# A change to a kernel

A Trainium2 kernel in Tile for eight cores. Each change is traced through the code before it is run; then its result is given, and at the end why.

## The inputs

From the reference program:

~~~python
kernel_name = 'mk_adaln_d1_jaxref_r4_8b40f5'
~~~

The reference program's inputs, by name, type and shape, before any split over the cores:

~~~text
L0_attn_x: bfloat16 [4, 1024, 256]
L0_attn_Wq: bfloat16 [256, 256]
L0_attn_bq: bfloat16 [256]
L0_attn_Wk: bfloat16 [256, 256]
L0_attn_bk: bfloat16 [256]
L0_attn_Wv: bfloat16 [256, 256]
L0_attn_bv: bfloat16 [256]
L0_ffn_gate_w: bfloat16 [256, 8]
L0_ffn_dense_1_w: bfloat16 [8, 1024, 256]
L0_ffn_dense_1_b: bfloat16 [8, 1024]
L0_ffn_dense_2_w: bfloat16 [8, 256, 512]
L0_ffn_dense_2_b: bfloat16 [8, 256]
L0_c: bfloat16 [4, 256]
L0_wmod: bfloat16 [256, 1536]
~~~

## The kernel

This version passes the check below. Lines that stand in the diff are not repeated here, as marked.

~~~python
import numpy as np
# ... lines 2 to 7 stand in the diff
U16 = mybir.dt.uint16
U32 = mybir.dt.uint32
I32 = mybir.dt.int32
A = mybir.ActivationFunctionType
OP = mybir.AluOpType
# ... lines 13 to 19 stand in the diff
        "L0_attn_x": (("core_a", "core_b"), "hbm", None),
        "L0_c": (("core_a", "core_b"), None),
        "L0_ffn_dense_1_w": ("core_a", ("core_b", "hbm"), None),
        "L0_ffn_dense_2_w": ("core_a", None, ("core_b", "hbm")),
    }
def _bf_consts():
    e = np.arange(256)
    f = np.arange(129)
    ang = 2 * np.pi * np.outer(e, f) / 256.0
    Fm = np.zeros((256, 260))
    Fm[:, 0:129] = np.cos(ang)
    Fm[:, 129] = np.cos(ang[:, 1])
    Fm[:, 130:259] = -np.sin(ang)
    Fm[:, 130] = 0.0
    Fm[:, 258] = 0.0
    Fm[:, 259] = -np.sin(ang[:, 1])
    d = np.arange(256)
    IA = 2 * np.cos(2 * np.pi * np.outer(np.arange(128), d) / 256.0)
    IA[0] = 1.0
    IB = -2 * np.sin(2 * np.pi * np.outer(np.arange(128), d) / 256.0)
# ... lines 40 to 108 stand in the diff
        nc.sync.dma_start(out=w2[:], in_=ins["L0_ffn_dense_2_w"][:, :, :].rearrange("e (t p) f -> p e t f", p=128))
# ... lines 110 to 134 stand in the diff
        nc.vector.memset(eps5[:], 1e-5)
        eps8 = cp.tile([128, 1], F32, name="eps8")
        nc.vector.memset(eps8[:], 1e-8)
        tiny = cp.tile([128, 1], F32, name="tiny")
        nc.vector.memset(tiny[:], 1e-19)
        st1 = cp.tile([128, 4, 6], F32, name="st1")
        mv1 = cp.tile([128, 4, 2], F32, name="mv1")
        for t in range(4):
            nc.vector.bn_stats(out=st1[:, t], in_=xt[:, t])
        for t in range(4):
            nc.vector.bn_aggr(out=mv1[:, t], in_=st1[:, t])
        def rstd_of(mv, n, nm):
            l = wp.tile([128, n], F32, name="lnv" + nm)
            r = cp.tile([128, n], F32, name="rstd" + nm)
# ... lines 149 to 160 stand in the diff
        nc.vector.tensor_copy(out=b1c[:], in_=rp2[:, :, 12:44])
        b1v = cp.tile([128, 32], F32, name="b1v")
        nc.vector.tensor_scalar(out=b1v[:], in0=b1c[:, 1], scalar1=1.0, scalar2=None, op0=OP.add)
        sc = cp.tile([128, 2], BF, name="sc")
        scn = cp.tile([128, 2], F32, name="scn")
        sce = cp.tile([128, 2], F32, name="sce")
        nc.vector.tensor_scalar(out=scn[:], in0=rT[:, :, 3], scalar1=-1.0, scalar2=80.0, op0=OP.mult, op1=OP.min)
        nc.scalar.activation(sce[:], scn[:], A.Exp)
        nc.vector.tensor_scalar(out=sce[:], in0=sce[:], scalar1=1.0, scalar2=None, op0=OP.add)
        nc.vector.reciprocal(out=scn[:], in_=sce[:])
        nc.vector.tensor_tensor(out=sc[:], in0=scn[:], in1=rT[:, :, 3], op=OP.mult)
        rstd1 = rstd_of(mv1[:, :, 1], 4, "a")
        xn = cp.tile([128, 4, 256], BF, name="xn")
        for t in range(4):
            nc.vector.tensor_scalar(out=xn[:, t], in0=xt[:, t], scalar1=mv1[:, t, 0:1], scalar2=rstd1[:, t:t + 1],
                                    op0=OP.subtract, op1=OP.mult)
        Aw = cp.tile([128, 3, 2, 260], BF, name="Aw")
        for j in range(3):
            for dt in range(2):
                pa = bank([128, 260])
                for k in range(2):
                    nc.tensor.matmul(pa, lhsT=wq[:, j, k, 128 * dt:128 * dt + 128], rhs=Fm[:, k], start=k == 0, stop=k == 1)
                if (j + dt) % 2:
                    nc.scalar.copy(Aw[:, j, dt], pa)
                else:
# ... lines 186 to 197 stand in the diff
                        nc.tensor.matmul(pmn[:, 2 * i + dt:2 * i + dt + 1],
                                         lhsT=wm[:, k, 256 * ch + 128 * dt:256 * ch + 128 * dt + 128],
                                         rhs=sc[:, k:k + 1], start=k == 0, stop=k == 1)
            m = cp.tile([128, len(chunks), 2], F32, name="mod" + nm)
            nc.vector.tensor_copy(out=m[:], in_=pmn.rearrange("p (a b) -> p a b", b=2))
            return m
        m1 = modcols([0, 1], "a")
# ... lines 205 to 211 stand in the diff
        nc.vector.tensor_scalar(out=hT[:, 0], in0=pt[:, 0], scalar1=ca1[:, 0:1], scalar2=m1[:, 0, 0:1], op0=OP.mult, op1=OP.add)
        nc.scalar.activation(hT[:, 1], pt[:, 1], A.Identity, bias=m1[:, 0, 1:2], scale=ca1[:, 1:2])
# ... lines 214 to 220 stand in the diff
                    nc.tensor.transpose(pw[:, o:o + 128], w1[:, i, g, 128 * dt:128 * dt + 128], ident)
            for t in range(2):
                nc.tensor.transpose(pw[:, 512 + 128 * t:640 + 128 * t], w2[:, i, t], ident)
            nc.vector.tensor_copy(out=wsend[:, i, 0:512], in_=pw[:, 0:512])
            nc.scalar.mul(wsend[:, i, 512:768], pw[:, 512:768], 1.0 / 1.702)
        for i in range(4):
            wtrans(i)
        def wgather(i):
            with tc.collective(replica_groups=CORES, shared_outs=[wr[:, i]], sems=1) as cc:
                (recv,) = cc.sems
                inc = cc.remote_dma_broadcast_einops(wr[:, i], wsend[:, i], remote_sem=recv, repeat="R p f -> S p R f")
                cc.wait_inc(recv, inc, acquire=[wr[:, i]])
        wgather(0)
        qh = cp.tile([128, 4, 2, 130], BF, name="qh")
        X = cp.tile([128, 4, 2, 130], BF, name="X")
        for t in range(4):
            z = wp.tile([128, 3, 260], BF, name="z")
            for j in range(3):
                pz = bank([128, 260])
                for dt in range(2):
                    nc.tensor.matmul(pz, lhsT=hT[:, dt, 128 * t:128 * t + 128], rhs=Aw[:, j, dt], start=dt == 0, stop=False)
                nc.tensor.matmul(pz, lhsT=ones[0:1, :], rhs=brow[0:1, j], start=False, stop=True)
                nc.scalar.copy(z[:, j], pz)
            sq = wp.tile([128, 3, 260], BF, name="sq")
            nc.vector.tensor_tensor(out=sq[:], in0=z[:], in1=z[:], op=OP.mult)
            m2 = wp.tile([128, 3, 130], BF, name="m2")
            nc.vector.tensor_tensor(out=m2[:], in0=sq[:, :, 0:130], in1=sq[:, :, 130:260], op=OP.add)
            lm = wp.tile([128, 3, 130], F32, name="lm")
            nc.scalar.activation(lm[:], m2[:], A.Ln, bias=tiny[:])
            mg = wp.tile([128, 3, 130], F32, name="mg")
            nc.scalar.activation(mg[:], lm[:], A.Exp, scale=0.5)
            u = wp.tile([128, 3, 130], F32, name="u")
            nc.scalar.activation(u[:], mg[:], A.Ln, bias=eps8[:])
            nc.vector.tensor_tensor(out=u[:, 1], in0=u[:, 1], in1=u[:, 2], op=OP.add)
            r = wp.tile([128, 2, 130], BF, name="r")
            nc.scalar.activation(r[:], u[:, 0:2], A.Exp, scale=-1.0)
            zz = z[:].rearrange("p j (h f) -> p j h f", h=2)
            nc.vector.tensor_tensor(out=qh[:, t], in0=zz[:, 0], in1=r[:, 0:1].broadcast_to([128, 2, 130]), op=OP.mult)
            kn = wp.tile([128, 2, 130], BF, name="kn")
            nc.vector.tensor_tensor(out=kn[:], in0=zz[:, 1], in1=r[:, 1:2].broadcast_to([128, 2, 130]), op=OP.mult)
            t1 = wp.tile([128, 2, 130], BF, name="t1")
            t2 = wp.tile([128, 2, 130], BF, name="t2")
            nc.vector.tensor_tensor(out=t1[:], in0=kn[:], in1=zz[:, 2, 0:1].broadcast_to([128, 2, 130]), op=OP.mult)
            nc.vector.tensor_tensor(out=t2[:], in0=kn[:], in1=zz[:, 2, 1:2].broadcast_to([128, 2, 130]), op=OP.mult)
# ... lines 265 to 271 stand in the diff
        nc.vector.tensor_copy(out=ex[:, 0], in_=pe)
        nc.vector.tensor_tensor(out=ex[:, 1], in0=pe, in1=ex[:, 0], op=OP.subtract)
        exr = cp.tile([8, 520], BF, name="exr")
        with tc.collective(replica_groups=CORES, shared_outs=[exr[:]], sems=1) as cc:
            (recv,) = cc.sems
            inc = cc.remote_dma_broadcast_einops(exr[:], ex[:].rearrange("p a f -> p (a f)"), remote_sem=recv,
                                                 repeat="R p f -> S (R p) f")
            cc.wait_inc(recv, inc, acquire=[exr[:]])
        for i in range(1, 4):
            wgather(i)
        m2c = modcols([3, 4, 5], "b")
        cb1 = cp.tile([128, 2], F32, name="cb1")
        nc.vector.tensor_scalar(out=cb1[:], in0=m2c[:, 1], scalar1=1.0, scalar2=None, op0=OP.add)
        def gclamp(out, g, shape, nm):
            s = cp.tile(shape, F32, name="gs" + nm)
            a = cp.tile(shape, F32, name="ga" + nm)
            nc.vector.tensor_scalar(out=s[:], in0=g, scalar1=0.0, scalar2=2.0, op0=OP.is_ge, op1=OP.mult)
            nc.vector.scalar_tensor_tensor(out=a[:], in0=s[:], scalar=-1.0, in1=g, op0=OP.add, op1=OP.mult)
            nc.vector.tensor_scalar(out=a[:], in0=a[:], scalar1=0.25, scalar2=None, op0=OP.max)
            nc.vector.scalar_tensor_tensor(out=out, in0=s[:], scalar=-1.0, in1=a[:], op0=OP.add, op1=OP.mult)
        gbc = cp.tile([128, 2], F32, name="gbc")
# ... lines 293 to 299 stand in the diff
        gclamp(gar[:], pga, [128, 256], "a")
        IFg = cp.tile([128, 2, 256], BF, name="IFg")
# ... lines 302 to 309 stand in the diff
            for tt in range(t):
                nc.tensor.matmul(S, lhsT=ones[:], rhs=Xf[:, tt], start=False, stop=False)
            nc.tensor.matmul(S, lhsT=pm[:], rhs=exr[:, 0:260], start=False, stop=False)
            nc.tensor.matmul(S, lhsT=pm[:], rhs=exr[:, 260:520], start=False, stop=True)
            sb = wp.tile([128, 2, 130], BF, name="sb")
            nc.scalar.copy(sb[:], S.rearrange("p (h f) -> p h f", h=2))
            t1 = wp.tile([128, 2, 130], BF, name="t1")
            t2 = wp.tile([128, 2, 130], BF, name="t2")
            nc.vector.tensor_tensor(out=t1[:], in0=sb[:], in1=qh[:, t, 0:1].broadcast_to([128, 2, 130]), op=OP.mult)
            nc.vector.tensor_tensor(out=t2[:], in0=sb[:], in1=qh[:, t, 1:2].broadcast_to([128, 2, 130]), op=OP.mult)
            Y = wp.tile([128, 2, 130], BF, name="Y")
# ... lines 321 to 332 stand in the diff
            st2 = wp.tile([128, 6], F32, name="st2")
            nc.vector.bn_stats(out=st2[:], in_=po)
            mv2 = wp.tile([128, 2], F32, name="mv2")
# ... lines 336 to 357 stand in the diff
        ed = cp.tile([128, 4], F32, name="ed")
        nc.scalar.activation(ed[:], dv[:], A.Exp)
# ... lines 360 to 435 stand in the diff
                pg = bank([128, 2, C])
                pv = bank([128, 2, C])
                for g, pb in ((0, pg), (1, pv)):
                    for jj in range(2):
# ... lines 440 to 446 stand in the diff
                    nc.vector.tensor_scalar(out=vsb[:, j], in0=pv[:, jj], scalar1=b1v[:, 4 * e + j:4 * e + j + 1], scalar2=10.0,
                                            op0=OP.add, op1=OP.min)
            nc.vector.tensor_scalar(out=gsb[:], in0=gsb[:], scalar1=9.0, scalar2=None, op0=OP.min)
            ssb = wp.tile([128, 4, C], BF, name="ssb")
# ... lines 451 to 480 stand in the diff
~~~

## The check

Each version is built for the chip and then run in the instruction-level simulator with its race detector on. The run must end, and the outputs must be finite and agree with the reference within bounds. A version can fail by a data race, a semaphore race, a deadlock, NaN or inf, wrong values, a read of memory that it has not written, or a refusal by the build. The simulator fills memory that was never written with NaN and refuses most reads of bytes that still belong to an earlier tile. Tile gives a tile its slot at its first write; tiles of one tag take their slots in the order in which the code first writes them, while other ready work may be reordered; a deadlock over slots is found when the kernel is built. The race detector takes semaphore waits and drains, with what follows from them, as order. Queue order serves between TensorE's matmuls and transposes, except in the row-tile case below; on another engine it does not order a compute instruction's write after an earlier compute instruction's read, whatever the distance. It also counts as data races, when nothing orders them, two engines on one PSUM bank and 32-partition quadrant, reads included; two matmuls from different row tiles of one tiling mode into one bank and quadrant; and two Pool instructions in which different Q7 cores both read or both write the same 16 partitions, the cores being counted from each operand's start partition. A wait on an engine's compute instruction covers its earlier compute instructions. Most reads of SBUF or PSUM bytes last written under another tensor's name are refused, padding included.

## Change 1, to the kernel above

~~~diff
--- before.py
+++ after.py
@@ -2,6 +2,7 @@
 import ml_dtypes
 from concourse import mybir
 import concourse.bass as bass
+from concourse.libnrt import ArmIdentity, PhysicalAddress, get_dma_mask_from_physical
 BF = mybir.dt.bfloat16
 F32 = mybir.dt.float32
 F16 = mybir.dt.float16
@@ -13,7 +14,7 @@
 AX = mybir.AxisListType
 C = 168
 NS = 8 * C
-NJ = NS // 16
+GROUPS = [[0, 1, 2, 3, 4], [5, 6, 7]]
 CORES = [list(range(8))]
 def input_shard_spec():
     return {
@@ -40,69 +41,80 @@
     IB[0] = (-1.0) ** d
     IF = np.stack([IA, IB]) / 256.0
     p = np.arange(128)
-    ident = np.eye(128)
     tri = (p[:, None] <= p[None, :]).astype(float)
     tris = (p[:, None] < p[None, :]).astype(float)
-    parts = [
-        Fm.reshape(2, 128, 260).transpose(1, 0, 2).reshape(128, 520),
-        ident,
-        tri,
-        tris,
-        IF.transpose(1, 0, 2).reshape(128, 512),
-    ]
-    return np.concatenate(parts, axis=1).astype(ml_dtypes.bfloat16)
+    io = np.tile(1.0 + np.arange(C)[None, :], (128, 1))
+    rest = np.concatenate([np.eye(128), tri, tris, IF.transpose(1, 0, 2).reshape(128, 512), io], axis=1)
+    return (Fm.reshape(2, 128, 260).transpose(1, 0, 2).reshape(128, 520).astype(ml_dtypes.bfloat16),
+            rest.astype(ml_dtypes.bfloat16))
 def _h_consts():
     p = np.arange(128)
     b16 = (p[:, None] % 16 == p[None, :] % 16).astype(float)
     oj = (p[:, None] // 16 == np.arange(8)[None, :]).astype(float)
-    io16 = np.tile(np.arange(128)[None, :] % 16, (128, 1))
-    io84 = np.tile(np.arange(NJ)[None, :], (128, 1))
-    tok = p[:, None] + 128 * np.arange(4)[None, :]
-    return np.concatenate([b16, oj, io16, io84, tok], axis=1).astype(np.float16)
+    return np.concatenate([b16, oj], axis=1).astype(np.float16)
 def _f_consts():
-    io8 = np.tile(np.arange(8)[None, :], (128, 1))
-    ce = np.tile((C * np.arange(8) - NS)[None, :], (128, 4))
-    return np.concatenate([io8, ce], axis=1).astype(np.float32)
+    io8 = np.arange(8)
+    ce = np.zeros((2, 8))
+    inn = np.zeros((2, 8))
+    zz = np.zeros((2, 8))
+    for g, es in enumerate(GROUPS):
+        for i, e in enumerate(es):
+            ce[g, e] = i * C - len(es) * C
+            inn[g, e] = 1.0
+        zz[g] = len(es) * C
+    row = np.concatenate([io8, ce.reshape(-1), inn.reshape(-1), zz.reshape(-1)])
+    return np.tile(row[None, :], (128, 1)).astype(np.float32)
 def _pm_consts():
     t = np.zeros((8, 8, 128))
     for r in range(8):
         if r % 2 == 1:
             t[r, r - 1, :] = 1.0
     return t.reshape(64, 128).astype(ml_dtypes.bfloat16)
+def _route(arm):
+    base = int(arm) // 8 * 8
+    phys = {ArmIdentity(base + j, n=256).logical % 8: (base + j) % 128 for j in range(8)}
+    rank = arm.logical % 8
+    dst = PhysicalAddress.from_phys(phys[0], node_id=arm.node_id_4)
+    if rank == 0:
+        return rank, dst, [bin(get_dma_mask_from_physical(phys[r], phys[0])).count("1") for r in range(1, 8)]
+    return rank, dst, get_dma_mask_from_physical(phys[rank], phys[0])
 def kernel(tc, ins, outs):
     nc = tc.nc
     x = ins["L0_attn_x"]
     with (
         tc.sbuf_pool(name="const", bufs=1) as cp,
         tc.sbuf_pool(name="work", bufs=2) as wp,
-        tc.psum_pool(name="ps", bufs=8) as ps,
+        tc.psum_pool(name="ps", bufs=1) as ps,
     ):
-        def bank(shape, dt=F32):
+        nbuf = {"A": 4, "B": 2, "C": 2}
+        def bank(shape, dt=F32, tag="A"):
             n = int(np.prod(shape[1:]))
-            t = ps.tile([128, 512 if dt == F32 else 1024], dt, name="bank", tag="bank")
+            t = ps.tile([128, 512 if dt == F32 else 1024], dt, name="bank" + tag, tag="bank" + tag, bufs=nbuf[tag])
             v = t[:shape[0], :n]
             if len(shape) == 3:
                 v = v.rearrange("p (a b) -> p a b", a=shape[1])
             return v
         nc.scalar.preload_act_table_set("natural_log_exp_and_others")
         pid = nc.sync.partition_id()
-        cb = cp.tile([128, 520 + 384 + 512], BF, name="cb")
-        cbd = nc.inline_tensor(_bf_consts(), name="cbd")
+        c0, c1 = _bf_consts()
         xt = cp.tile([128, 4, 256], BF, name="xt")
         nc.sync.dma_start(out=xt[:], in_=x[0].rearrange("(t p) d -> p t d", p=128))
-        nc.scalar.dma_start(out=cb[:], in_=cbd[:])
+        cF = cp.tile([128, 520], BF, name="cF")
+        nc.scalar.dma_start(out=cF[:], in_=nc.inline_tensor(c0, name="cFd")[:])
+        wq = cp.tile([128, 3, 2, 256], BF, name="wq")
+        for i, n in enumerate(["Wq", "Wk", "Wv"]):
+            (nc.sync, nc.scalar, nc.sync)[i].dma_start(out=wq[:, i], in_=ins["L0_attn_" + n][:, :].rearrange("(k p) d -> p k d", p=128))
         rows = cp.tile([44, 256], BF, name="rows")
         for i, n in enumerate(["bq", "bk", "bv"]):
             nc.scalar.dma_start(out=rows[i:i + 1, :], in_=ins["L0_attn_" + n][None, :])
         nc.scalar.dma_start(out=rows[3:4, :], in_=ins["L0_c"][:, :])
-        nc.scalar.dma_start(out=rows[4:12, :], in_=ins["L0_ffn_dense_2_b"][:, :])
-        nc.scalar.dma_start(out=rows[12:44, :], in_=ins["L0_ffn_dense_1_b"][:, :].rearrange("e (j c) -> (e j) c", c=256))
-        wq = cp.tile([128, 3, 2, 256], BF, name="wq")
-        for i, n in enumerate(["Wq", "Wk", "Wv"]):
-            nc.sync.dma_start(out=wq[:, i], in_=ins["L0_attn_" + n][:, :].rearrange("(k p) d -> p k d", p=128))
+        cb = cp.tile([128, 384 + 512 + C], BF, name="cb")
+        nc.sync.dma_start(out=cb[:], in_=nc.inline_tensor(c1, name="cbd")[:])
         wm = cp.tile([128, 2, 1536], BF, name="wm")
         wmv = ins["L0_wmod"][:, :].rearrange("(k p) m -> p k m", p=128)
         nc.sync.dma_start(out=wm[:, :, 0:512], in_=wmv[:, :, 0:512])
+        nc.scalar.dma_start(out=rows[4:12, :], in_=ins["L0_ffn_dense_2_b"][:, :])
+        nc.scalar.dma_start(out=rows[12:44, :], in_=ins["L0_ffn_dense_1_b"][:, :].rearrange("e (j c) -> (e j) c", c=256))
         w1 = cp.tile([128, 4, 2, 256], BF, name="w1")
         nc.sync.dma_start(out=w1[:], in_=ins["L0_ffn_dense_1_w"][:, :, :].rearrange("e (f g) d -> f e g d", g=2))
         w2 = cp.tile([128, 4, 2, 128], BF, name="w2")
@@ -110,25 +122,25 @@
         nc.sync.dma_start(out=wm[:, :, 512:1536], in_=wmv[:, :, 512:1536])
         gw = cp.tile([128, 2, 8], BF, name="gw")
         nc.scalar.dma_start(out=gw[:], in_=ins["L0_ffn_gate_w"][:, :].rearrange("(t p) e -> p t e", p=128))
-        hc = cp.tile([128, 128 + 8 + 128 + NJ + 4], F16, name="hc")
+        hc = cp.tile([128, 136], F16, name="hc")
         nc.scalar.dma_start(out=hc[:], in_=nc.inline_tensor(_h_consts(), name="hcd")[:])
-        fc = cp.tile([128, 40], F32, name="fc")
+        fc = cp.tile([128, 56], F32, name="fc")
         nc.scalar.dma_start(out=fc[:], in_=nc.inline_tensor(_f_consts(), name="fcd")[:])
         pm = cp.tile([8, 128], BF, name="pm")
         pmd = nc.inline_tensor(_pm_consts(), name="pmd")
         nc.sync.dma_start(out=pm[:], in_=pmd[bass.ds(pid * 8, 8), :])
-        Fm = cb[:, 0:520].rearrange("p (k f) -> p k f", k=2)
-        ident = cb[:, 520:648]
-        tri = cb[:, 648:776]
-        tris = cb[:, 776:904]
-        IFc = cb[:, 904:1416].rearrange("p (k f) -> p k f", k=2)
+        Fm = cF[:].rearrange("p (k f) -> p k f", k=2)
+        ident = cb[:, 0:128]
+        tri = cb[:, 128:256]
+        tris = cb[:, 256:384]
+        IFc = cb[:, 384:896].rearrange("p (k f) -> p k f", k=2)
+        iota1 = cb[:, 896:896 + C]
         b16 = hc[:, 0:128]
         oj = hc[:, 128:136]
-        io16 = hc[:, 136:264]
-        io84 = hc[:, 264:264 + NJ]
-        tokid = hc[:, 264 + NJ:268 + NJ]
         io8 = fc[:, 0:8]
-        ce = fc[:, 8:40].rearrange("p (t e) -> p t e", t=4)
+        ceg = fc[:, 8:24].rearrange("p (g e) -> p g e", g=2)
+        ing = fc[:, 24:40].rearrange("p (g e) -> p g e", g=2)
+        zg = fc[:, 40:56].rearrange("p (g e) -> p g e", g=2)
         ones = cp.tile([128, 128], BF, name="ones")
         nc.vector.memset(ones[:], 1.0)
         eps5 = cp.tile([128, 1], F32, name="eps5")
@@ -149,12 +161,12 @@
             nc.scalar.activation(l[:], mv, A.Ln, bias=eps5[:])
             nc.scalar.activation(r[:], l[:], A.Exp, scale=-0.5)
             return r
-        rp = bank([128, 24], BF)
+        rp = bank([128, 24], BF, tag="C")
         for k in range(2):
             nc.tensor.transpose(rp[:, 12 * k:12 * k + 12], rows[0:12, 128 * k:128 * k + 128], ident[0:12, 0:12])
         rT = cp.tile([128, 2, 12], BF, name="rT")
         nc.vector.tensor_copy(out=rT[:], in_=rp.rearrange("p (k a) -> p k a", k=2))
-        rp2 = bank([128, 2, 44], BF)
+        rp2 = bank([128, 2, 44], BF, tag="C")
         for g in range(2):
             nc.tensor.transpose(rp2[:, g], rows[0:44, g:256:2], ident[0:44, 0:44])
         b1c = cp.tile([128, 2, 32], F32, name="b1c")
@@ -186,12 +198,12 @@
                     nc.vector.tensor_copy(out=Aw[:, j, dt], in_=pa)
         brow = cp.tile([1, 3, 260], BF, name="brow")
         for j in range(3):
-            pb = bank([1, 260])
+            pb = bank([1, 260], tag="C")
             for k in range(2):
                 nc.tensor.matmul(pb, lhsT=rT[:, k, j:j + 1], rhs=Fm[:, k], start=k == 0, stop=k == 1)
             nc.scalar.copy(brow[:, j], pb)
         def modcols(chunks, nm):
-            pmn = bank([128, 2 * len(chunks)])
+            pmn = bank([128, 2 * len(chunks)], tag="B")
             for i, ch in enumerate(chunks):
                 for dt in range(2):
                     for k in range(2):
@@ -205,7 +217,7 @@
         ca1 = cp.tile([128, 2], F32, name="ca1")
         nc.vector.tensor_scalar(out=ca1[:], in0=m1[:, 1], scalar1=1.0, scalar2=None, op0=OP.add)
         hT = cp.tile([128, 2, 512], BF, name="hT")
-        pt = bank([128, 2, 512], BF)
+        pt = bank([128, 2, 512], BF, tag="B")
         for t in range(4):
             for dt in range(2):
                 nc.tensor.transpose(pt[:, dt, 128 * t:128 * t + 128], xn[:, t, 128 * dt:128 * dt + 128], ident)
@@ -214,7 +226,7 @@
         wsend = cp.tile([128, 4, 768], BF, name="wsend")
         wr = cp.tile([128, 4, 8, 768], BF, name="wr")
         def wtrans(i):
-            pw = bank([128, 768], BF)
+            pw = bank([128, 768], BF, tag="C")
             for dt in range(2):
                 for g in range(2):
                     o = (dt * 2 + g) * 128
@@ -265,7 +277,7 @@
             nc.vector.tensor_tensor(out=X[:, t, 0], in0=t1[:, 0], in1=t2[:, 1], op=OP.subtract)
             nc.vector.tensor_tensor(out=X[:, t, 1], in0=t1[:, 1], in1=t2[:, 0], op=OP.add)
         Xf = X[:].rearrange("p t h f -> p t (h f)")
-        pe = bank([1, 260])
+        pe = bank([1, 260], tag="B")
         for t in range(4):
             nc.tensor.matmul(pe, lhsT=ones[:, 0:1], rhs=Xf[:, t], start=t == 0, stop=t == 3)
         ex = cp.tile([1, 2, 260], BF, name="ex")
@@ -293,7 +305,7 @@
         gclamp(gbc[:], m2c[:, 2], [128, 2], "b")
         b2c = cp.tile([128, 2, 8], F32, name="b2c")
         nc.vector.tensor_copy(out=b2c[:], in_=rT[:, :, 4:12])
-        pga = bank([128, 256])
+        pga = bank([128, 256], tag="B")
         for k in range(2):
             nc.tensor.matmul(pga, lhsT=sc[:, k:k + 1].broadcast_to([128, 128]), rhs=wm[:, k, 512:768], start=k == 0, stop=k == 1)
         gar = cp.tile([128, 256], F32, name="gar")
@@ -302,8 +314,13 @@
         for k in range(2):
             nc.vector.tensor_tensor(out=IFg[:, k], in0=IFc[:, k], in1=gar[:], op=OP.mult)
         x2 = cp.tile([128, 4, 256], F32, name="x2")
-        h2T = cp.tile([128, 512, 2], BF, name="h2T")
-        gts = cp.tile([128, 4, 8], F32, name="gts")
+        xn2 = cp.tile([128, 4, 256], BF, name="xn2")
+        oh = cp.tile([128, 2, 4, 8], F32, name="oh")
+        mk = cp.tile([128, 4, 8], BF, name="mk")
+        v8 = cp.tile([128, 4, 8], F32, name="v8")
+        i8 = cp.tile([128, 4, 8], U32, name="i8")
+        pos = cp.tile([128, 4, 8], F32, name="pos")
+        D = cp.tile([128, 4, 8, C], BF, name="D")
         for t in range(4):
             S = bank([128, 260])
             nc.tensor.matmul(S, lhsT=tri, rhs=Xf[:, t], start=True, stop=False)
@@ -321,12 +338,12 @@
             nc.vector.tensor_tensor(out=Y[:, 0], in0=t1[:, 0], in1=t2[:, 1], op=OP.add)
             nc.vector.tensor_tensor(out=Y[:, 1], in0=t1[:, 1], in1=t2[:, 0], op=OP.subtract)
             nc.vector.tensor_copy(out=Y[:, 1, 0:1], in_=Y[:, 0, 128:129])
-            py = bank([128, 2, 128], BF)
+            py = bank([128, 2, 128], BF, tag="C")
             for k in range(2):
                 nc.tensor.transpose(py[:, k], Y[:, k, 0:128], ident)
             YT = wp.tile([128, 2, 128], BF, name="YT")
             nc.scalar.copy(YT[:], py)
-            po = bank([128, 256])
+            po = bank([128, 256], tag="B")
             nc.tensor.matmul(po, lhsT=ident, rhs=xt[:, t], start=True, stop=False)
             for k in range(2):
                 nc.tensor.matmul(po, lhsT=YT[:, k], rhs=IFg[:, k], start=False, stop=k == 1)
@@ -336,22 +353,33 @@
             nc.vector.bn_aggr(out=mv2[:], in_=st2[:])
             nc.scalar.copy(x2[:, t], po)
             r2 = rstd_of(mv2[:, 1:2], 1, "b%d" % t)
-            xn2 = wp.tile([128, 256], BF, name="xn2")
-            nc.vector.tensor_scalar(out=xn2[:], in0=po, scalar1=mv2[:, 0:1], scalar2=r2[:], op0=OP.subtract, op1=OP.mult)
-            ph = bank([128, 2, 128], BF)
-            for k in range(2):
-                nc.tensor.transpose(ph[:, k], xn2[:, 128 * k:128 * k + 128], ident)
-            for k in range(2):
-                nc.vector.tensor_scalar(out=h2T[:, 128 * t:128 * t + 128, k], in0=ph[:, k], scalar1=cb1[:, k:k + 1],
-                                        scalar2=m2c[:, 0, k:k + 1], op0=OP.mult, op1=OP.add)
+            nc.vector.tensor_scalar(out=xn2[:, t], in0=po, scalar1=mv2[:, 0:1], scalar2=r2[:], op0=OP.subtract, op1=OP.mult)
+            ph = bank([128, 2, 128], BF, tag="C")
+            for k in range(2):
+                nc.tensor.transpose(ph[:, k], xn2[:, t, 128 * k:128 * k + 128], ident)
+            h2T = wp.tile([128, 2, 128], BF, name="h2T")
+            nc.vector.tensor_scalar(out=h2T[:, 0], in0=ph[:, 0], scalar1=cb1[:, 0:1], scalar2=m2c[:, 0, 0:1], op0=OP.mult, op1=OP.add)
+            nc.scalar.activation(h2T[:, 1], ph[:, 1], A.Identity, bias=m2c[:, 0, 1:2], scale=cb1[:, 1:2])
             pg = bank([128, 8])
             for k in range(2):
-                nc.tensor.matmul(pg, lhsT=h2T[:, 128 * t:128 * t + 128, k], rhs=gw[:, k], start=k == 0, stop=k == 1)
-            nc.scalar.copy(gts[:, t], pg)
-        v8 = cp.tile([128, 4, 8], F32, name="v8")
-        i8 = cp.tile([128, 4, 8], U32, name="i8")
-        for t in range(4):
-            nc.vector.max_with_indices(out_max=v8[:, t], out_indices=i8[:, t], in_=gts[:, t])
+                nc.tensor.matmul(pg, lhsT=h2T[:, k], rhs=gw[:, k], start=k == 0, stop=k == 1)
+            gts = wp.tile([128, 8], F32, name="gts")
+            nc.vector.tensor_copy(out=gts[:], in_=pg)
+            nc.vector.max_with_indices(out_max=v8[:, t], out_indices=i8[:, t], in_=gts[:])
+            idf = wp.tile([128, 2], F32, name="idf")
+            nc.vector.tensor_copy(out=idf[:], in_=i8[:, t, 0:2])
+            for k in range(2):
+                nc.vector.tensor_scalar(out=oh[:, k, t], in0=io8, scalar1=idf[:, k:k + 1], scalar2=None, op0=OP.is_equal)
+            nc.vector.tensor_tensor(out=mk[:, t], in0=oh[:, 0, t], in1=oh[:, 1, t], op=OP.add)
+            pp = bank([128, 8])
+            nc.tensor.matmul(pp, lhsT=tris, rhs=mk[:, t], start=True, stop=t == 0)
+            for tt in range(t):
+                nc.tensor.matmul(pp, lhsT=ones[:], rhs=mk[:, tt], start=False, stop=tt == t - 1)
+            pq = wp.tile([128, 8], BF, name="pq")
+            nc.vector.scalar_tensor_tensor(out=pq[:], in0=pp, scalar=1.0, in1=mk[:, t], op0=OP.add, op1=OP.mult)
+            nc.scalar.copy(pos[:, t], pp)
+            nc.vector.tensor_tensor(out=D[:, t], in0=iota1[:, None, :].broadcast_to([128, 8, C]),
+                                    in1=pq[:, :, None].broadcast_to([128, 8, C]), op=OP.is_equal)
         wk = cp.tile([128, 2, 4], F32, name="wk")
         dv = cp.tile([128, 4], F32, name="dv")
         nc.vector.tensor_tensor(out=dv[:], in0=v8[:, :, 1], in1=v8[:, :, 0], op=OP.subtract)
@@ -360,76 +388,50 @@
         nc.vector.tensor_scalar(out=dv[:], in0=ed[:], scalar1=1.0, scalar2=None, op0=OP.add)
         nc.vector.reciprocal(out=wk[:, 0], in_=dv[:])
         nc.vector.tensor_tensor(out=wk[:, 1], in0=wk[:, 0], in1=ed[:], op=OP.mult)
-        idf = cp.tile([128, 4, 2], F32, name="idf")
-        nc.vector.tensor_copy(out=idf[:], in_=i8[:, :, 0:2])
-        oh = cp.tile([128, 2, 4, 8], BF, name="oh")
-        for k in range(2):
-            nc.vector.tensor_tensor(out=oh[:, k], in0=io8[:, None, :].broadcast_to([128, 4, 8]),
-                                    in1=idf[:, :, k:k + 1].broadcast_to([128, 4, 8]), op=OP.is_equal)
-        mk = cp.tile([128, 4, 8], BF, name="mk")
-        nc.vector.tensor_tensor(out=mk[:], in0=oh[:, 0], in1=oh[:, 1], op=OP.add)
-        pp = bank([128, 4, 8])
-        nc.tensor.matmul(pp, lhsT=tris, rhs=mk[:], start=True, stop=False)
-        for i in range(3):
-            nc.tensor.matmul(pp[:, i + 1:4], lhsT=ones[:], rhs=mk[:, 0:3 - i], start=False, stop=i == 2)
-        pos = cp.tile([128, 4, 8], F32, name="pos")
-        nc.vector.tensor_copy(out=pos[:], in_=pp)
-        def dispatch(rnd):
-            sfx = "r%d" % rnd
-            ok = cp.tile([128, 4, 8], F32, name="ok" + sfx)
-            nc.vector.tensor_scalar(out=ok[:], in0=pos[:], scalar1=float(C * rnd + C), scalar2=None, op0=OP.is_lt)
-            bs = cp.tile([128, 4, 8], F32, name="bs" + sfx)
-            nc.vector.tensor_tensor(out=bs[:], in0=pos[:], in1=ce, op=OP.add)
-            nc.vector.tensor_tensor(out=bs[:], in0=bs[:], in1=ok[:], op=OP.mult)
-            sl = cp.tile([128, 2, 4], F32, name="sl" + sfx)
-            tm = cp.tile([128, 2, 4, 8], F32, name="tm" + sfx)
-            for k in range(2):
-                nc.vector.tensor_tensor(out=tm[:, k], in0=bs[:], in1=oh[:, k], op=OP.mult)
-            nc.vector.tensor_reduce(out=sl[:], in_=tm[:], axis=AX.X, op=OP.add)
-            slf = cp.tile([128, 8], F32, name="slf" + sfx)
-            nc.vector.tensor_scalar(out=slf[:], in0=sl[:].rearrange("p k t -> p (k t)"), scalar1=float(NS), scalar2=None, op0=OP.add)
-            sli = cp.tile([128, 8], I32, name="sli" + sfx)
-            nc.vector.tensor_copy(out=sli[:], in_=slf[:])
-            ji = cp.tile([128, 2, 8], I32, name="ji" + sfx)
-            nc.vector.tensor_scalar(out=ji[:, 0], in0=sli[:], scalar1=4, scalar2=None, op0=OP.arith_shift_right)
-            nc.vector.tensor_scalar(out=ji[:, 1], in0=sli[:], scalar1=15, scalar2=None, op0=OP.bitwise_and)
-            jr = cp.tile([128, 2, 8], F16, name="jr" + sfx)
-            nc.vector.tensor_copy(out=jr[:], in_=ji[:])
-            L = cp.tile([128, 8, 128], F16, name="L" + sfx)
-            nc.vector.tensor_tensor(out=L[:], in0=io16[:, None, :].broadcast_to([128, 8, 128]),
-                                    in1=jr[:, 1, :, None].broadcast_to([128, 8, 128]), op=OP.is_equal)
-            R = cp.tile([128, 8, NJ], F16, name="R" + sfx)
-            nc.vector.tensor_tensor(out=R[:], in0=io84[:, None, :].broadcast_to([128, 8, NJ]),
-                                    in1=jr[:, 0, :, None].broadcast_to([128, 8, NJ]), op=OP.is_equal)
-            for k in range(2):
-                nc.vector.tensor_tensor(out=R[:, 4 * k:4 * k + 4], in0=R[:, 4 * k:4 * k + 4],
-                                        in1=tokid[:, :, None].broadcast_to([128, 4, NJ]), op=OP.mult)
-            pi = bank([128, NJ])
-            for q in range(8):
-                nc.tensor.matmul(pi, lhsT=L[:, q], rhs=R[:, q], start=q == 0, stop=q == 7)
-            idD = cp.tile([128, NJ], U16, name="idD" + sfx)
-            nc.vector.tensor_scalar(out=idD[:], in0=pi, scalar1=2.0, scalar2=None, op0=OP.mult)
-            W = cp.tile([128, 8, 8], F16, name="W" + sfx)
-            nc.vector.tensor_tensor(out=W[:], in0=oj[:, None, :].broadcast_to([128, 8, 8]),
-                                    in1=slf[:, :, None].broadcast_to([128, 8, 8]), op=OP.mult)
-            pc = bank([128, 64])
-            nc.tensor.matmul(pc, lhsT=b16, rhs=W[:].rearrange("p a b -> p (a b)"), start=True, stop=True)
-            idC = cp.tile([128, 2, 32], U16, name="idC" + sfx)
-            nc.vector.tensor_scalar(out=idC[:], in0=pc.rearrange("p (k a) -> p k a", k=2), scalar1=2.0, scalar2=None, op0=OP.mult)
-            return idD, idC
-        idD, idC = dispatch(0)
-        hg = cp.tile([128, NS, 2], BF, name="hg")
-        for s0 in range(0, NS, 512):
-            n = min(512, NS - s0)
-            nc.gpsimd.indirect_copy(hg[:, s0:s0 + n], h2T[:], idD[:, s0 // 16:(s0 + n) // 16], i_know_this_is_slow=True)
-        y = cp.tile([128, NS + 8, 2], BF, name="y")
-        nc.gpsimd.memset(y[:, NS:], 0.0)
+        ok = cp.tile([128, 4, 8], F32, name="ok")
+        nc.gpsimd.tensor_scalar(out=ok[:], in0=pos[:], scalar1=float(C), scalar2=None, op0=OP.is_lt)
+        s4 = [128, 4, 8]
+        sl = cp.tile([128, 2, 2, 4], F32, name="sl")
+        for g in range(2):
+            va = cp.tile(s4, F32, name="va%d" % g)
+            vb = cp.tile(s4, F32, name="vb%d" % g)
+            nc.gpsimd.tensor_tensor(out=va[:], in0=pos[:], in1=ceg[:, g, None, :].broadcast_to(s4), op=OP.add)
+            nc.gpsimd.tensor_tensor(out=vb[:], in0=ok[:], in1=ing[:, g, None, :].broadcast_to(s4), op=OP.mult)
+            nc.gpsimd.tensor_tensor(out=va[:], in0=va[:], in1=vb[:], op=OP.mult)
+            tm = cp.tile([128, 2, 4, 8], F32, name="tm%d" % g)
+            for k in range(2):
+                nc.gpsimd.tensor_tensor(out=tm[:, k], in0=va[:], in1=oh[:, k], op=OP.mult)
+            nc.vector.tensor_reduce(out=sl[:, g], in_=tm[:], axis=AX.X, op=OP.add)
+        slf = cp.tile([128, 2, 8], F32, name="slf")
+        nc.gpsimd.tensor_tensor(out=slf[:], in0=sl[:].rearrange("p g k t -> p g (k t)"), in1=zg, op=OP.add)
+        W = cp.tile([128, 16, 8], F16, name="W")
+        nc.gpsimd.tensor_tensor(out=W[:], in0=oj[:, None, :].broadcast_to([128, 16, 8]),
+                                in1=slf[:].rearrange("p g a -> p (g a)")[:, :, None].broadcast_to([128, 16, 8]), op=OP.mult)
+        pc = bank([128, 128], tag="B")
+        nc.tensor.matmul(pc, lhsT=b16, rhs=W[:].rearrange("p a b -> p (a b)"), start=True, stop=True)
+        idC = cp.tile([128, 2, 2, 32], U16, name="idC")
+        nc.vector.tensor_scalar(out=idC[:], in0=pc.rearrange("p (g k a) -> p g k a", g=2, k=2), scalar1=2.0, scalar2=None, op0=OP.mult)
+        hg = cp.tile([128, 2, NS], BF, name="hg")
+        ys = []
+        for g, es in enumerate(GROUPS):
+            y = cp.tile([128, len(es) * C + 8, 2], BF, name="y%d" % g)
+            nc.gpsimd.memset(y[:, len(es) * C:], 0.0)
+            ys.append(y)
         b2g = cp.tile([128, 2, 8], F32, name="b2g")
         for k in range(2):
             nc.vector.tensor_scalar(out=b2g[:, k], in0=b2c[:, k], scalar1=gbc[:, k:k + 1], scalar2=None, op0=OP.mult)
-        for e in range(8):
+        def disp(e0, e1):
+            n = (e1 - e0) * C
+            pd = [bank([128, n], tag="C") for _ in range(2)]
+            for dt in range(2):
+                for t in range(4):
+                    nc.tensor.matmul(pd[dt], lhsT=xn2[:, t, 128 * dt:128 * dt + 128], rhs=D[:, t, e0:e1].rearrange("p e c -> p (e c)"),
+                                     start=t == 0, stop=t == 3)
+            nc.vector.tensor_scalar(out=hg[:, 0, C * e0:C * e1], in0=pd[0], scalar1=cb1[:, 0:1], scalar2=m2c[:, 0, 0:1], op0=OP.mult, op1=OP.add)
+            nc.scalar.activation(hg[:, 1, C * e0:C * e1], pd[1], A.Identity, bias=m2c[:, 0, 1:2], scale=cb1[:, 1:2])
+        hhs = {}
+        def up(e):
             i, a = e % 4, e // 4
-            hs = hg[:, C * e:C * e + C]
             gsb = wp.tile([128, 4, C], BF, name="gsb")
             vsb = wp.tile([128, 4, C], BF, name="vsb")
             for jp in range(2):
@@ -440,7 +442,7 @@
                         j = 2 * jp + jj
                         for dt in range(2):
                             o = (dt * 2 + g) * 128
-                            nc.tensor.matmul(pb[:, jj], lhsT=wr[:, i, 4 * a + j, o:o + 128], rhs=hs[:, :, dt], start=dt == 0, stop=dt == 1)
+                            nc.tensor.matmul(pb[:, jj], lhsT=wr[:, i, 4 * a + j, o:o + 128], rhs=hg[:, dt, C * e:C * e + C], start=dt == 0, stop=dt == 1)
                 for jj in range(2):
                     j = 2 * jp + jj
                     nc.scalar.activation(gsb[:, j], pg[:, jj], A.Identity, bias=b1c[:, 0, 4 * e + j:4 * e + j + 1])
@@ -451,30 +453,62 @@
             nc.scalar.activation(ssb[:], gsb[:], A.Silu, scale=1.702)
             hh = wp.tile([128, 4, C], BF, name="hh")
             nc.vector.scalar_tensor_tensor(out=hh[:], in0=vsb[:], scalar=-8.0, in1=ssb[:], op0=OP.max, op1=OP.mult)
-            py = bank([128, 2, C])
+            hhs[e] = hh
+        def down(e):
+            i, a = e % 4, e // 4
+            hh = hhs.pop(e)
+            g = 0 if e in GROUPS[0] else 1
+            o = GROUPS[g].index(e) * C
+            py = bank([128, 2, C], tag="B")
             for dt in range(2):
                 for j in range(4):
                     nc.tensor.matmul(py[:, dt], lhsT=wr[:, i, 4 * a + j, 512 + 128 * dt:640 + 128 * dt], rhs=hh[:, j], start=j == 0, stop=j == 3)
-            for dt in range(2):
-                nc.scalar.activation(y[:, C * e:C * e + C, dt], py[:, dt], A.Identity, bias=b2g[:, dt, e:e + 1], scale=gbc[:, dt:dt + 1])
-        gk = []
-        for k in range(2):
-            gt = cp.tile([128, 512, 2], BF, name="gk%d" % k)
-            nc.gpsimd.indirect_copy(gt[:], y[:], idC[:, k], i_know_this_is_slow=True)
-            gk.append(gt)
+            nc.scalar.activation(ys[g][:, o:o + C, 0], py[:, 0], A.Identity, bias=b2g[:, 0, e:e + 1], scale=gbc[:, 0:1])
+            nc.vector.tensor_scalar(out=ys[g][:, o:o + C, 1], in0=py[:, 1], scalar1=gbc[:, 1:2], scalar2=b2g[:, 1, e:e + 1], op0=OP.mult, op1=OP.add)
+        gk = [[None, None], [None, None]]
+        def gather(g):
+            for k in range(2):
+                gt = cp.tile([128, 512, 2], BF, name="gk%d%d" % (g, k))
+                nc.gpsimd.indirect_copy(gt[:], ys[g][:], idC[:, g, k], i_know_this_is_slow=True)
+                gk[g][k] = gt
+        with tc.manual_schedule(engines={mybir.EngineType.PE}):
+            disp(0, 1)
+            up(0)
+            disp(1, 4)
+            for e in range(1, 8):
+                up(e)
+                if e == 2:
+                    disp(4, 7)
+                if e == 5:
+                    disp(7, 8)
+                down(e - 1)
+                if e - 1 == GROUPS[0][-1]:
+                    gather(0)
+            down(7)
+            gather(1)
         ot = cp.tile([128, 4, 256], BF, name="ot")
         for t in range(4):
-            pk = bank([128, 2, 256], BF)
+            pk = bank([128, 2, 256])
             for k in range(2):
                 for dt in range(2):
-                    nc.tensor.transpose(pk[:, k, 128 * dt:128 * dt + 128], gk[k][:, 128 * t:128 * t + 128, dt], ident)
+                    for g in range(2):
+                        nc.tensor.matmul(pk[:, k, 128 * dt:128 * dt + 128], lhsT=gk[g][k][:, 128 * t:128 * t + 128, dt], rhs=ident,
+                                         start=g == 0, stop=g == 1)
             nc.vector.scalar_tensor_tensor(out=x2[:, t], in0=pk[:, 0], scalar=wk[:, 0, t:t + 1], in1=x2[:, t], op0=OP.mult, op1=OP.add)
             nc.vector.scalar_tensor_tensor(out=ot[:, t], in0=pk[:, 1], scalar=wk[:, 1, t:t + 1], in1=x2[:, t], op0=OP.mult, op1=OP.add)
-        oa = cp.tile([128, 8, 1024], BF, name="oa")
-        with tc.collective(replica_groups=CORES, shared_outs=[oa[:]], sems=1) as cc:
-            (recv,) = cc.sems
-            inc = cc.remote_dma_broadcast_einops(oa[:], ot[:].rearrange("p t d -> p (t d)"), remote_sem=recv, repeat="R p f -> S p R f")
-            cc.wait_inc(recv, inc, acquire=[oa[:]])
-        ov = outs[0][:, :, :].rearrange("b (h t p) d -> p (b h) t d", p=128, t=4)
-        for r in range(8):
-            (nc.sync if r % 2 else nc.scalar).dma_start(out=ov[:, r], in_=oa[:, r].rearrange("p (t d) -> p t d", t=4))
+        og = cp.tile([128, 4, 8, 256], BF, name="og")
+        with tc.collective(replica_groups=CORES, shared_outs=[og[:]], sems=4) as cc:
+            for arm in tc.SwitchCoreId([mybir.EngineType.Pool], n=256):
+                rank, dst, masks = _route(arm)
+                if rank == 0:
+                    cc.wait_entry_barrier(synchronizes=[og[:]])
+                for t in range(4):
+                    if rank == 0:
+                        cc.wait_inc(cc.sems[t], sum(masks), acquire=[og[:, t]])
+                    else:
+                        cc.remote_dma(og[:, t, rank], ot[:, t], remote_sem=cc.sems[t], pid=dst.pnc, routing_id=dst.rid,
+                                      dma_engine_mask=masks)
+        ov = outs[0][:, :, :].rearrange("b (h t p) d -> p t (b h) d", p=128, t=4)
+        for t in range(4):
+            nc.scalar.dma_start(out=ov[:, t, 0], in_=ot[:, t])
+            nc.sync.dma_start(out=ov[:, t, 1:8], in_=og[:, t, 1:8])
~~~

### Trace

1. The diff in order.
 - Import and `GROUPS` (experts 0–4, 5–7).
 - Constants split into `cF` [128,520], `cb` [128,1064], `hc` [128,136], `fc` [128,56].
 - `_route`: per-core destination and DMA masks.
 - PSUM tags A/B/C with 4/2/2 buffers.
 - Load order of `wq`, `rows`, `cb`.
 - Constant slices, and tags for `rp`, `rp2`, `pb`, `pmn`, `pt`, `pw`, `pe`, `pga`, `py`, `po`.
 - Per-t gating: `xn2`, `h2T`, `gts`, `oh`, `mk`, `pos`, `D`.
 - Combine indices: Pool arithmetic, `slf`, `W`, `idC`.
 - `disp`, `up`, `down`, `gather` under a manual PE schedule.
 - `pk` by matmul, and a final send to rank 0 through `og`.

2. Constants. `rest` is 128+128+128+512+168 = 1064 columns, and the tile is 384+512+C = 1064. `iota1` is 896:1064. `fc` is 8+16+16+16 = 56, cut at 8, 24, 40 and 56. `hc` is 128+8. All widths agree, and each piece is loaded under the name that is read.

3. PSUM space and slots. 4+2+2 = 8 banks, the whole of PSUM. Each tile is 512 fp32 or 1024 bf16, which is 2 KiB. `disp(1,4)` needs 3·168 = 504 fp32 columns. `pk` is now fp32, 2·256 = 512. `up` uses 2·168 = 336. `pc` is 128. Each output fits one bank.

4. Can the fixed PE order deadlock? The order is disp(0,1), up(0), disp(1,4), up(1), down(0), up(2), disp(4,7), down(1), up(3), and so on. disp takes both C slots, and their readers are Vector and Scalar evacuations that need only the matmuls before them. up(e) takes four A banks, released by its own activations and tensor_scalars. `hh` has two slots: up(1) fills the second, down(0) reads the first, then up(2) reuses the first. At the end, up(7) follows down(5), so hh5's slot is free while hh6 is held. up(4) needs columns from disp(4,7), issued after up(2); up(7) needs disp(7,8), issued after up(5). Each need points backwards in PE order, so no cycle forms.

5. Accumulation flags. `pk[:, k, dt]` runs start at g=0 and stop at g=1, then the next region starts. The Trainium skill's PSUM page says a first_mm clears bits over the whole bank and quadrants, but not data. The earlier region is complete when that happens, so it survives. `pp` at t=0 has start and stop together; at t=3 it is tris, then three ones-matmuls, the stop falling at tt=2. Two concurrent open groups in one bank never occur; `pd[0]` and `pd[1]` are separate tiles.

6. Dispatch values. `pq` = (position+1)·mask in bf16. Slots 1..168 are exact. Larger positions up to 256 are exact and match nothing; those past 256 round to at least 256. A zero mask gives 0, and iota starts at 1. So D is one-hot for kept tokens. `disp` forms xn2ᵀ·D with tokens contracted, and then applies cb1 and m2c. Scaling after selection equals scaling before it. Empty slots become the finite shift m2c, which no gather selects.

7. Combine indices. For group 0, expert 4, position 10: ce = 4·168−840 = −168; va = −158; plus 840 gives 682 = 4·168+10. For an expert outside the group, or past capacity, the product is 0 and the slot is 840, the first memset pad row. Group 1 gives i·168−504, plus 504, with pad 504. `slf` and `zg` are both [128,2,8]. W in fp16 holds 840 exactly. Pool operands are all SBUF, so the ban on Pool reading PSUM is not touched.

8. Group outputs. down(0..4) writes rows 0..840 of `ys[0]`; down(5..7) writes 0..504 of `ys[1]`. Both dt columns are written, one by Scalar and one by Vector. Their reads share the `py` bank, but Tile serialises same-bank pairs of two engines within a tensor. The pad is written by `nc.gpsimd.memset`. The sum of the two gathers, one of which is always a zero pad row, is the wanted row. Contracting `gk` with `ident` transposes it.

9. Two engines on one bank in the gating: `pp` is read by Vector for `pq` and by Scalar for `pos`, and `ph` by both. Each is one tile, so Tile's bank tracker orders them. Space: D is 10752 bytes, `og` replaces `oa` at 16384 each, `gk` doubles by 4096; `h2T`, L, R and smaller tiles go. The large pieces, with `wr` at 49152, stay far below 208 KiB.

10. Final collective on rank 0. Seven peers write `og[:, t, rank]`, ranks 1..7. Rank 0 waits on `cc.sems[t]` for `sum(masks)`, the seven popcounts. Each t has its own semaphore, so increments for t=1 cannot satisfy the wait for t=0. Each sender passes the mask computed from the same two physical arguments that rank 0 counts, so the totals agree provided each mask bit gives one increment. The Trainium skill does not say that for remote DMA. Slice 0 is not sent and is read from `ot[:, t]`.

11. What do ranks 1..7 read? `nc.sync.dma_start(out=ov[:, t, 1:8], in_=og[:, t, 1:8])` runs on every core, yet only rank 0's `og` is filled. On the others these bytes are never written, so NaN enters their own `outs`, and `ov[:, t, 0]` there holds their own rows. The old code broadcast to all. Whether this breaks the check depends on whether outputs are taken from rank 0 alone; no printed line decides it. The routing of everything to `phys[0]` is coherent only with a result taken from rank 0.

12. Entry order: rank 0 calls `cc.wait_entry_barrier(synchronizes=[og[:]])` before any wait. `og` is fresh with no earlier reader, so an early remote write has nothing to overwrite. The final reads on rank 0 follow `acquire=[og[:, t]]`.

13. Weighing. Arithmetic, slots, banks and flags all close. The riskiest new access is the read of `og[:, t, 1:8]`. On rank 0 it is closed by `cc.wait_inc(cc.sems[t], sum(masks), acquire=[og[:, t]])`. On the other ranks it is unwritten, and would surface as a read of memory never written if those cores' outputs or reads count. The forecast leans to a pass, with that read as the main doubt.

Verdict before the run: it passes the check (chance of passing: 62 in 100).

### Result

The version read memory that it had not written, or went out of bounds.

~~~text
concourse.bass_interp.WorkerFailure: Worker process crashed during simulation: 6 (exit code 1), 8 (exit code 1)
Worker 6 raised RuntimeError: Attempt to read data for sbuf tensor og_1274 (id: 209) accessed memory that's uninitialized
(The other workers' errors are in this exception's `raised`, and on stderr.)
~~~

## Trying a fix

Step 11 found it. Workers 6 and 8 stop on `og_1274`: `dst` is always `phys[0]`, while every core reads `og[:, t, 1:8]`. Every core also writes `outs`, so each needs all eight rows; a per-slice broadcast supplies them, where a zero fill would only silence the message.

~~~diff
--- before.py
+++ after.py
@@ -498,17 +498,10 @@
             nc.vector.scalar_tensor_tensor(out=ot[:, t], in0=pk[:, 1], scalar=wk[:, 1, t:t + 1], in1=x2[:, t], op0=OP.mult, op1=OP.add)
         og = cp.tile([128, 4, 8, 256], BF, name="og")
-        with tc.collective(replica_groups=CORES, shared_outs=[og[:]], sems=4) as cc:
-            for arm in tc.SwitchCoreId([mybir.EngineType.Pool], n=256):
-                rank, dst, masks = _route(arm)
-                if rank == 0:
-                    cc.wait_entry_barrier(synchronizes=[og[:]])
-                for t in range(4):
-                    if rank == 0:
-                        cc.wait_inc(cc.sems[t], sum(masks), acquire=[og[:, t]])
-                    else:
-                        cc.remote_dma(og[:, t, rank], ot[:, t], remote_sem=cc.sems[t], pid=dst.pnc, routing_id=dst.rid,
-                                      dma_engine_mask=masks)
+        for t in range(4):
+            with tc.collective(replica_groups=CORES, shared_outs=[og[:, t]], sems=1) as cc:
+                (recv,) = cc.sems
+                inc = cc.remote_dma_broadcast_einops(og[:, t], ot[:, t], remote_sem=recv, repeat="R p f -> S p R f")
+                cc.wait_inc(recv, inc, acquire=[og[:, t]])
         ov = outs[0][:, :, :].rearrange("b (h t p) d -> p t (b h) d", p=128, t=4)
         for t in range(4):
-            nc.scalar.dma_start(out=ov[:, t, 0], in_=ot[:, t])
-            nc.sync.dma_start(out=ov[:, t, 1:8], in_=og[:, t, 1:8])
+            (nc.sync if t % 2 else nc.scalar).dma_start(out=ov[:, t], in_=og[:, t])
~~~

Each collective has the form of `wgather`: every sender fills its row of `og[:, t]` on all eight cores, and the output DMA waits for that slice's count. Row 0 now also comes from `og`, so no core writes its own rows in its place. The `sems=` arguments still add up to nine, as before the patch, and SBUF is unchanged. The main risk is a fault in values or races elsewhere that the crash hid. Chance of passing: 84 in 100.

The patched version passed the check.

The message names `og_1274` for worker 6 alone; worker 8 crashed too, but its error is not printed. The run confirms that with all eight rows of `og` filled on every core nothing else fails; it says nothing of the `_route` send, and the patched version was not run on a chip. The patch cures the fault but gives up the send to `phys[0]` alone and the store of row 0 from `ot`, leaving `_route` and its import unused. That each core "needs all eight rows" is not shown: no printed line says whose `outs` counts. Making the output stores on rank 0 alone would be the narrower change. It serves only if no other core's `outs` counts.

## Why change 1 failed

The deciding rule, that most reads of unwritten memory are refused, comes from the check and holds on whichever core makes the read. Waiting cannot help on a core of nonzero rank: no write to its `og` exists. The replaced code pushed `ot` into `oa` on every core, which is what made an unconditional store safe there.

On a chip the same code sends stale SBUF bytes from seven cores to their `outs[0]`. Whether that corrupts the result depends on whether those cores share the output or have it read, which no printed line shows (not run).

The trace in hindsight. Step 11 found the place and stated that ranks 1 to 7 never have these bytes written. It then assumed that the fault counts only if those cores' outputs are taken. The check refuses the read itself, so its rule decided what the step called undecided and the owner of the output did not matter, and no NaN entered an `outs` as the step said: the run stopped at the read. Step 13 repeated the condition and forecast a pass.

Step 12 holds: it quoted `cc.wait_entry_barrier(synchronizes=[og[:]])` of the rank 0 arm, and `og` has a name of its own in the pool `cp`, so no earlier tile's reader uses its slot.

Step 9's "`og` replaces `oa` at 16384 each" is right: 4·8·256·2 and 8·1024·2 bytes. Its `gk` growth is also right, four tiles of 2048 bytes against two. Its `h2T` does not go, though: it becomes a smaller tile in `wp`, which leaves the sum below the limit all the same.

To carry over. When an all-to-all push becomes a send to one core, check every later read of the receive buffer on the cores that no longer receive: most reads there of bytes that nothing else has written are refused, whoever uses the result.
